# A change to a kernel

A Trainium2 kernel in Tile for eight cores. Each change is traced through the code before it is run; then its result is given, and at the end why.

## The inputs

From the reference program:

~~~python
kernel_name = 'mk_seq_preln_d1_jaxref_r4_ae2892'
~~~

The reference program's inputs, by name, type and shape, before any split over the cores:

~~~text
L0_attn_x: bfloat16 [16, 1024, 256]
L0_attn_W_omega: bfloat16 [256, 256]
L0_attn_b_omega: bfloat16 [256]
L0_attn_log_scale: bfloat16 [256]
L0_attn_ln_gamma: bfloat16 [1024]
L0_attn_ln_beta: bfloat16 [1024]
L0_attn_W1: bfloat16 [512, 1024]
L0_attn_b1: bfloat16 [512]
L0_attn_W2: bfloat16 [256, 512]
L0_attn_b2: bfloat16 [256]
L0_ffn_W1: bfloat16 [1024, 256]
L0_ffn_b1: bfloat16 [1024]
L0_ffn_W2: bfloat16 [256, 1024]
L0_ffn_b2: bfloat16 [256]
~~~

## The kernel

This version passes the check below.

~~~python
import numpy as np
import ml_dtypes
import concourse.bass as bass
import concourse.tile as tile
from concourse import mybir
from concourse.libnrt import (
    PhysicalAddress,
    get_dma_mask_from_physical,
    logical_to_physical_core_id,
)
BF = mybir.dt.bfloat16
F32 = mybir.dt.float32
I32 = mybir.dt.int32
I16 = mybir.dt.int16
ACT = mybir.ActivationFunctionType
ALU = mybir.AluOpType
PSUM = bass.MemoryType.PSUM
S = 1024
D = 256
EPS = 1e-5
TURN = 65536.0
SIN_SCALE = float(np.float32(2 * np.pi / TURN * (1 - 4e-7)))
CORES = 8
GROUPS = [
    (0, 0, 256),
    (0, 256, 384),
    (0, 640, 384),
    (1, 0, 384),
    (1, 384, 384),
    (1, 768, 128),
    (1, 896, 128),
]
def input_shard_spec():
    every = ("core_a", "core_b", "hbm")
    return {
        "L0_attn_x": (every, None, None),
        "L0_attn_W1": (("core_a", "core_b"), None),
        "L0_attn_b1": (("core_a", "core_b"),),
        "L0_attn_ln_beta": ("hbm",),
        "L0_attn_W2": (every, None),
    }
def kernel(tc, ins, outs):
    nc = tc.nc
    out = outs[0]
    x = ins["L0_attn_x"]
    v, s, g, pe = nc.vector, nc.scalar, nc.gpsimd, nc.tensor
    pos = np.arange(1, S + 1, dtype=np.float64)
    ps = 1.0 / np.sqrt(pos)
    rows_np = np.stack([np.sqrt((pos - 1) / pos), ps]).astype(np.float32)
    tok = np.stack(
        [np.sqrt(pos) / 1024, ps / 1024, ps * ps / 1024, np.sqrt(pos), ps, ps], axis=-1
    )
    tok_np = np.concatenate(
        [tok[t0 : t0 + n].reshape(128, n // 128, 6) for _, t0, n in GROUPS], axis=1
    ).astype(np.float32)
    col0 = np.cumsum([0] + [n // 128 for _, _, n in GROUPS]).tolist()
    rows_d = nc.inline_tensor(rows_np, name="rows_c")
    tok_d = nc.inline_tensor(tok_np, name="tok_c")
    id_d = nc.inline_tensor(np.eye(128, dtype=ml_dtypes.bfloat16), name="ident_c")
    from contextlib import ExitStack
    with ExitStack() as st:
        cp = st.enter_context(tc.tile_pool(name="consts", bufs=1))
        wn = st.enter_context(tc.tile_pool(name="wnat", bufs=1))
        sp = st.enter_context(tc.tile_pool(name="work", bufs=2))
        sm = st.enter_context(tc.tile_pool(name="small", bufs=3))
        po = st.enter_context(tc.tile_pool(name="outp", bufs=1))
        pmm = st.enter_context(tc.tile_pool(name="pmm", bufs=3, space=PSUM))
        ptr = st.enter_context(tc.tile_pool(name="ptr", bufs=1, space=PSUM))
        ptk = st.enter_context(tc.tile_pool(name="ptk", bufs=2, space=PSUM))
        pom = st.enter_context(tc.tile_pool(name="pom", bufs=2, space=PSUM))
        xt = {}
        def load_x(gi, eng):
            b, t0, n = GROUPS[gi]
            k = n // 128
            t = cp.tile([128, k, D], BF, name=f"x{gi}")
            eng.dma_start(
                out=t[:], in_=x[b, t0 : t0 + n, :].rearrange("(p i) d -> p i d", p=128)
            )
            xt[gi] = t
        ident = cp.tile([128, 128], BF, name="ident")
        ratio = cp.tile([128, S], F32, name="ratio")
        btab = cp.tile([128, 2, S], F32, name="btab")
        tokc = cp.tile([128, 16, 6], F32, name="tokc")
        vrow = wn.tile([20, 128], BF, name="vrow")
        f_n = wn.tile([128, 2, 256], BF, name="f_n")
        wo_n = wn.tile([128, 2, 256], BF, name="wo_n")
        w1_n = wn.tile([128, 2, 512], BF, name="w1_n")
        w2_n = wn.tile([32, 512], BF, name="w2_n")
        b1_c = wn.tile([128, 1], BF, name="b1_c")
        def colvec(name, k, eng):
            t = wn.tile([128, k], BF, name=f"cv_{name}")
            eng.dma_start(out=t[:], in_=ins[name].rearrange("(k p) -> p k", p=128))
            return t
        load_x(0, nc.sync)
        nc.sync.dma_start(out=tokc[:], in_=tok_d[:, :, :])
        s.dma_start(out=wo_n[:], in_=ins["L0_attn_W_omega"].rearrange("(h p) d -> p h d", p=128))
        ls_c = colvec("L0_attn_log_scale", 2, s)
        bo_c = colvec("L0_attn_b_omega", 2, s)
        nc.sync.dma_start(out=ident[:], in_=id_d[:, :])
        nc.sync.dma_start(
            out=btab[:, 1, :256], in_=rows_d[1:2, :256].partition_broadcast(128)
        )
        pid = nc.sync.partition_id()
        half = pid % 2
        nc.sync.dma_start(
            out=f_n[:, 0, :], in_=ins["L0_ffn_W1"][bass.ds(pid * 128, 128), :]
        )
        nc.sync.dma_start(
            out=f_n[:, 1, :].rearrange("p (h k) -> p h k", h=2),
            in_=ins["L0_ffn_W2"].rearrange("(h p) k -> p h k", p=128)[
                :, :, bass.ds(pid * 128, 128)
            ],
        )
        for q in range(2):
            hq = half if q == 0 else 1 - half
            nc.sync.dma_start(
                out=w1_n[:, q, :], in_=ins["L0_attn_W1"][:, bass.ds(hq * 512, 512)]
            )
            nc.sync.dma_start(
                out=vrow[4 * q : 4 * q + 4, :],
                in_=ins["L0_attn_ln_gamma"].rearrange("(k p) -> k p", p=128)[bass.ds(hq * 4, 4), :],
            )
        g.dma_start(
            out=vrow[8:12, :], in_=ins["L0_attn_ln_beta"].rearrange("(k p) -> k p", p=128)
        )
        g.dma_start(
            out=vrow[12:20, :], in_=ins["L0_ffn_b1"].rearrange("(k p) -> k p", p=128)
        )
        g.dma_start(out=b1_c[:], in_=ins["L0_attn_b1"].rearrange("(p o) -> p o", o=1))
        load_x(1, nc.sync)
        nc.sync.dma_start(out=w2_n[:], in_=ins["L0_attn_W2"][:, :])
        load_x(2, nc.sync)
        nc.sync.dma_start(out=ratio[:, :256], in_=rows_d[0:1, :256].partition_broadcast(128))
        nc.sync.dma_start(
            out=btab[:, 1, 256:], in_=rows_d[1:2, 256:].partition_broadcast(128)
        )
        b2r = cp.tile([128, 256], BF, name="b2r")
        nc.sync.dma_start(out=b2r[:], in_=ins["L0_attn_b2"][:].partition_broadcast(128))
        nc.sync.dma_start(out=ratio[:, 256:], in_=rows_d[0:1, 256:].partition_broadcast(128))
        fb2r = cp.tile([128, 256], BF, name="fb2r")
        nc.sync.dma_start(out=fb2r[:], in_=ins["L0_ffn_b2"][:].partition_broadcast(128))
        for gi in range(3, len(GROUPS)):
            load_x(gi, nc.sync)
        ones_b = cp.tile([128, 1], BF, name="ones_b")
        v.memset(ones_b[:], 1.0)
        ones_f = cp.tile([128, 128], F32, name="ones_f")
        v.memset(ones_f[:], 1.0)
        halfpi = cp.tile([128, 1], F32, name="halfpi")
        v.memset(halfpi[:], float(np.pi / 2))
        mhalf = cp.tile([128, 16], F32, name="mhalf")
        v.memset(mhalf[:], -0.5)
        w = {}
        els = cp.tile([128, 2], F32, name="els")
        bvec = cp.tile([128, 2], F32, name="bvec")
        W2O, AW, F1O, F2O, BW = 516, 644, 0, 256, 512
        pay = cp.tile([128, AW], BF, name="pay")
        payb = cp.tile([128, BW], BF, name="payb")
        wcat = cp.tile([128, CORES, AW], BF, name="wcat")
        fcat = cp.tile([128, CORES, BW], BF, name="fcat")
        def transpose_blocks(dst_evac, blocks, width):
            t = pmm.tile([128, 1024], BF, name="tr", tag="mm")
            for off, n, src in blocks:
                pe.transpose(t[:, off : off + n], src, ident[:n, :n])
            dst_evac(t[:, :width])
        g.memset(pay[:, 514:516], 0.0)
        dummy = wn.tile([128, 2], F32, name="dummy")
        def prep_vec():
            s.activation(dummy[:, 0:1], halfpi[:], ACT.Exp)
            s.activation(els[:], ls_c[:], ACT.Exp)
            v.tensor_scalar(
                out=els[:], in0=els[:], scalar1=float(TURN / (2 * np.pi)), scalar2=None,
                op0=ALU.mult,
            )
            v.tensor_tensor(out=bvec[:], in0=els[:], in1=bo_c[:], op=ALU.mult)
        def prep_btab(a, b):
            for h in range(2):
                g.tensor_scalar(
                    out=btab[:, h, a:b], in0=btab[:, 1, a:b], scalar1=bvec[:, h : h + 1],
                    scalar2=0.0, op0=ALU.mult, op1=ALU.add,
                )
        def prep_wo():
            wo_s = wn.tile([128, 2, 256], BF, name="wo_s")
            for h in range(2):
                v.tensor_scalar(
                    out=wo_s[:, h, :], in0=wo_n[:, h, :], scalar1=els[:, h : h + 1],
                    scalar2=None, op0=ALU.mult,
                )
            woT = cp.tile([128, 2, 256], BF, name="woT")
            transpose_blocks(
                lambda p: s.copy(out=woT[:].rearrange("p a b -> p (a b)"), in_=p),
                [
                    (kd * 256 + e * 128, 128, wo_s[:, e, kd * 128 : (kd + 1) * 128])
                    for kd in range(2)
                    for e in range(2)
                ],
                512,
            )
            w["woT"] = woT
        vec = cp.tile([128, 20], F32, name="vec")
        vecb = cp.tile([128, 20], BF, name="vecb")
        w1T = wn.tile([128, 1024], BF, name="w1T")
        ps1 = {}
        def prep_w1_tr():
            t = pmm.tile([128, 1024], BF, name="tr", tag="mm")
            pe.transpose(t[:, :20], vrow[:], ident[:20, :20])
            v.tensor_copy(out=vec[:], in_=t[:, :20])
            v.tensor_copy(out=vecb[:], in_=t[:, :20])
        def prep_w1_half(q, e):
            transpose_blocks(
                lambda p: e(out=w1T[:, q * 512 : (q + 1) * 512], in_=p),
                [(k * 128, 128, w1_n[:, q, k * 128 : (k + 1) * 128]) for k in range(4)],
                512,
            )
        def prep_w2_tr():
            transpose_blocks(
                lambda p: s.copy(out=pay[:, W2O:], in_=p),
                [(k * 32, 32, w2_n[:, k * 128 : (k + 1) * 128]) for k in range(4)],
                128,
            )
        def prep_w1_mean():
            gm = wn.tile([128, 8], BF, name="gm")
            v.tensor_scalar(
                out=gm[:], in0=vec[:, 0:8], scalar1=1.0 / 1024, scalar2=None, op0=ALU.mult
            )
            t = pmm.tile([128, 512], F32, name="mps", tag="mm")
            for k in range(8):
                pe.matmul(
                    t[:, :128], gm[:, k : k + 1].to_broadcast([128, 128]),
                    w1T[:, k * 128 : (k + 1) * 128], start=k == 0, stop=k == 7,
                )
            u = pmm.tile([128, 512], F32, name="cps", tag="mm")
            for k in range(4):
                pe.matmul(
                    u[:, 0:1], w1T[:, k * 128 : (k + 1) * 128], vecb[:, 8 + k : 9 + k],
                    start=k == 0, stop=k == 3,
                )
            ps1["mean"], ps1["c"] = t, u
        def prep_w1():
            for k in range(4):
                v.scalar_tensor_tensor(
                    out=pay[:, k * 128 : (k + 1) * 128], in0=w1T[:, k * 128 : (k + 1) * 128],
                    scalar=vec[:, k : k + 1], in1=ps1["mean"][:, :128],
                    op0=ALU.mult, op1=ALU.subtract,
                )
            c = wn.tile([128, 1], F32, name="chalf")
            v.scalar_tensor_tensor(
                out=c[:], in0=b1_c[:], scalar=0.5, in1=ps1["c"][:, 0:1],
                op0=ALU.mult, op1=ALU.add,
            )
            v.tensor_copy(out=pay[:, 512:513], in_=c[:])
            v.tensor_tensor(
                out=pay[:, 513:514], in0=c[:], in1=pay[:, 512:513], op=ALU.subtract
            )
        asum = wn.tile([128, 2], F32, name="asum")
        part = wn.tile([1, 2], F32, name="part")
        parts = wn.tile([1, CORES, 2], F32, name="parts")
        fq = wn.tile([128, 2, 256], BF, name="fq")
        def prep_abs():
            for q in range(2):
                v.tensor_reduce(
                    out=asum[:, q : q + 1], in_=f_n[:, q, :], axis=mybir.AxisListType.X,
                    op=ALU.add, apply_absolute_value=True,
                )
            t = ptr.tile([128, 16], F32, name="aps", tag="tr")
            pe.matmul(t[0:1, 0:2], ones_f[:, 0:1], asum[:], start=True, stop=True)
            v.tensor_copy(out=part[:], in_=t[0:1, 0:2])
            inc = cc.remote_dma_broadcast_einops(
                parts[:], part[:], remote_sem=cc.sems[NG + 1], repeat="R p f -> S p R f"
            )
            cc.wait_inc(cc.sems[NG + 1], inc, acquire=[parts[:]])
        def prep_quant():
            aps_ = pmm.tile([128, 512], F32, name="aps2", tag="mm")
            aps = aps_[:, :16]
            pe.matmul(
                aps, ones_f[0:1, :], parts[:].rearrange("p r f -> p (r f)"),
                start=True, stop=True,
            )
            tot = wn.tile([128, 2], F32, name="tot")
            v.tensor_reduce(
                out=tot[:], in_=aps.rearrange("p (r f) -> p f r", f=2),
                axis=mybir.AxisListType.X, op=ALU.add,
            )
            th = wn.tile([128, 4], F32, name="th")
            c = 0.5 / float(1024 * 256)
            for q, sg in enumerate((1.0, -1.0)):
                v.tensor_scalar(
                    out=th[:, 2 * q : 2 * q + 2], in0=tot[:], scalar1=sg * c,
                    scalar2=sg * 0.5 * EPS, op0=ALU.mult, op1=ALU.add,
                )
            lo = wn.tile([128, 2, 256], BF, name="qlo")
            hi = wn.tile([128, 2, 256], BF, name="qhi")
            for q in range(2):
                v.tensor_scalar(
                    out=hi[:, q, :], in0=f_n[:, q, :], scalar1=th[:, q : q + 1], scalar2=None,
                    op0=ALU.is_gt,
                )
                v.tensor_scalar(
                    out=lo[:, q, :], in0=f_n[:, q, :], scalar1=th[:, 2 + q : 3 + q],
                    scalar2=None, op0=ALU.is_lt,
                )
            v.tensor_tensor(out=fq[:], in0=hi[:], in1=lo[:], op=ALU.subtract)
        def prep_f_tr():
            transpose_blocks(
                lambda p: s.copy(out=payb[:], in_=p),
                [(q * 128, 128, fq[:, q // 2, (q % 2) * 128 :][:, :128]) for q in range(4)],
                512,
            )
        def gather(dst, src, sem):
            inc = cc.remote_dma_broadcast_einops(
                dst[:], src[:], remote_sem=sem, repeat="R p f -> S p R f"
            )
            cc.wait_inc(sem, inc, acquire=[dst[:]])
        def warm(n):
            t = ptk.tile([128, 512], F32, name="warm", tag="tk")
            for _ in range(n):
                pe.matmul(
                    t[:], w["woT"][:, 0, :128], w["woT"][:].rearrange("p a b -> p (a b)"),
                    start=True, stop=True,
                )
        def prep_bias():
            ca = wn.tile([128, 2, 4], F32, name="ca")
            cv = wcat[:].rearrange("p (m two) f -> p two m f", two=2)
            for q in range(2):
                v.tensor_tensor(
                    out=ca[:, q, :], in0=cv[:, q, :, 512], in1=cv[:, q, :, 513], op=ALU.add
                )
            c1 = cp.tile([128, 4], F32, name="c1")
            v.tensor_tensor(out=c1[:], in0=ca[:, 0, :], in1=ca[:, 1, :], op=ALU.add)
            w["c1"] = c1
            w["fb1"] = vec[:, 12:20]
        G = {gi: {} for gi in range(len(GROUPS))}
        NG = len(GROUPS)
        LAST = NG - 1
        def dims(gi):
            b, t0, N = GROUPS[gi]
            return t0, N, N // 128, col0[gi]
        lnt = cp.tile([128, 8, 16], F32, name="lnt")
        junk = wn.tile([128, 2, D], BF, name="junk")
        sums = cp.tile([128, 2, 16], F32, name="sums")
        def ln_views(gi):
            t0, N, k, i0 = dims(gi)
            names = ("ve", "rstd", "rp", "nmean", "r1", "nb2", "v1", "var")
            G[gi].update({n: lnt[:, j, i0 : i0 + k] for j, n in enumerate(names)})
        def a_ln(gi):
            t0, N, k, i0 = dims(gi)
            xg = xt[gi]
            bst = sm.tile([128, 4, 6], F32, name="bst", tag="bst")
            mv = sm.tile([128, 4, 2], F32, name="mv", tag="mv")
            for i in range(k):
                v.bn_stats(out=bst[:, i, :], in_=xg[:, i, :])
            for i in range(k):
                v.bn_aggr(out=mv[:, i, :], in_=bst[:, i, :])
            ln_views(gi)
            q = G[gi]
            q["var"] = mv[:, :k, 1]
            g.tensor_scalar(out=q["ve"], in0=q["var"], scalar1=1.0, scalar2=EPS, op0=ALU.mult, op1=ALU.add)
            g.tensor_tensor(out=q["rstd"], in0=q["ve"], in1=mhalf[:, :k], op=ALU.pow)
            v.tensor_scalar(out=q["nmean"], in0=mv[:, :k, 0], scalar1=-1.0, scalar2=None, op0=ALU.mult)
        def ln_cols(i0, i1, e):
            ve, rstd, rp, nmean, r1, nb2, v1, var = (lnt[:, j, i0:i1] for j in range(8))
            e.tensor_tensor(out=rp, in0=rstd, in1=tokc[:, i0:i1, 4], op=ALU.mult)
        def ln_rest(gi0, gi1):
            i0, i1 = col0[gi0], col0[gi1]
            ve, rstd, rp, nmean, r1, nb2, v1, var = (lnt[:, j, i0:i1] for j in range(8))
            if gi1 - gi0 == 1:
                var = G[gi0]["var"]
            g.tensor_scalar(out=r1, in0=rstd, scalar1=1.0, scalar2=1.0, op0=ALU.mult, op1=ALU.add)
            g.tensor_tensor(out=nb2, in0=nmean, in1=rstd, op=ALU.mult)
            g.tensor_tensor(out=v1, in0=rstd, in1=rstd, op=ALU.mult)
            g.tensor_tensor(out=v1, in0=v1, in1=var, op=ALU.mult)
            g.tensor_scalar(out=v1, in0=v1, scalar1=0.25, scalar2=EPS, op0=ALU.mult, op1=ALU.add)
        def ln_sums(gi, i):
            c = col0[gi] + i
            s.activation(junk[:, 0, :], xt[gi][:, i, :], ACT.Copy, accum_out=sums[:, 0, c : c + 1])
            s.activation(junk[:, 1, :], xt[gi][:, i, :], ACT.Square, accum_out=sums[:, 1, c : c + 1])
        def ln_batch(gi0, gi1):
            i0, i1 = col0[gi0], col0[gi1]
            for gi in range(gi0, gi1):
                ln_views(gi)
            ve, rstd, rp, nmean, r1, nb2, v1, var = (lnt[:, j, i0:i1] for j in range(8))
            g.tensor_scalar(
                out=nmean, in0=sums[:, 0, i0:i1], scalar1=-1.0 / D, scalar2=0.0,
                op0=ALU.mult, op1=ALU.add,
            )
            g.tensor_tensor(out=r1, in0=nmean, in1=nmean, op=ALU.mult)
            g.tensor_scalar(
                out=ve, in0=sums[:, 1, i0:i1], scalar1=1.0 / D, scalar2=0.0,
                op0=ALU.mult, op1=ALU.add,
            )
            g.tensor_tensor(out=var, in0=ve, in1=r1, op=ALU.subtract)
            g.tensor_scalar(out=var, in0=var, scalar1=0.0, scalar2=0.0, op0=ALU.max, op1=ALU.add)
            g.tensor_scalar(out=ve, in0=var, scalar1=1.0, scalar2=EPS, op0=ALU.mult, op1=ALU.add)
            g.tensor_tensor(out=rstd, in0=ve, in1=mhalf[:, : i1 - i0], op=ALU.pow)
            ln_cols(i0, i1, g)
            ln_rest(gi0, gi1)
        def a_xp(gi):
            t0, N, k, i0 = dims(gi)
            xg, q = xt[gi], G[gi]
            e = v if gi < 1 else g
            if gi < 3:
                ln_cols(i0, i0 + k, e)
            xp = sp.tile([128, 4, D], BF, name="xp", tag="xp", bufs=2)
            for i in range(k):
                e.tensor_scalar(
                    out=xp[:, i, :], in0=xg[:, i, :], scalar1=q["nmean"][:, i : i + 1],
                    scalar2=q["rp"][:, i : i + 1], op0=ALU.add, op1=ALU.mult,
                )
            q["xp"] = xp
        def a_xres(gi):
            t0, N, k, i0 = dims(gi)
            xg, q = xt[gi], G[gi]
            xres = sp.tile([128, 4, D], BF, name="xres", tag="xres", bufs=3)
            for i in range(k):
                g.tensor_scalar(
                    out=xres[:, i, :], in0=xg[:, i, :], scalar1=q["r1"][:, i : i + 1],
                    scalar2=q["nb2"][:, i : i + 1], op0=ALU.mult, op1=ALU.add,
                )
                g.tensor_tensor(out=xres[:, i, :], in0=xres[:, i, :], in1=b2r[:], op=ALU.add)
            q["xres"] = xres
        def a_tr(gi):
            t0, N, k, i0 = dims(gi)
            xp = G[gi]["xp"]
            xpT = sp.tile([128, 2, 512], BF, name="xpT", tag="xpT")
            tp = ptr.tile([128, 2, 512], BF, name="tp", tag="tr")
            for i in range(k):
                for h in range(2):
                    pe.transpose(
                        tp[:, h, i * 128 : (i + 1) * 128], xp[:, i, h * 128 : (h + 1) * 128], ident[:]
                    )
            s.copy(
                out=xpT[:, :, :N].rearrange("f h (p i) -> f h i p", i=k),
                in_=tp[:, :, :N].rearrange("f h (i p) -> f h i p", i=k),
            )
            G[gi]["xpT"] = xpT
        def a_om(gi, h):
            t0, N, k, i0 = dims(gi)
            xpT = G[gi]["xpT"]
            if h == 0:
                G[gi]["phi"] = sp.tile([128, 2, 512], I32, name="phi", tag="phi")
            phi = G[gi]["phi"]
            if True:
                om = pom.tile([128, 512], F32, name="om", tag="om")
                for kd in range(2):
                    pe.matmul(
                        om[:, :N], w["woT"][:, kd, h * 128 : (h + 1) * 128], xpT[:, kd, :N],
                        start=kd == 0, stop=kd == 1,
                    )
                G[gi]["om", h] = om
        def a_scan(gi):
            t0, N, k, i0 = dims(gi)
            phi = G[gi]["phi"]
            for h in range(2):
                om = G[gi]["om", h]
                init = 0.0
                if t0:
                    pN = GROUPS[gi - 1][2]
                    init = G[gi - 1]["phi"][:, h, pN - 1 : pN]
                v.tensor_tensor_scan(
                    phi[:, h, :N], btab[:, h, t0 : t0 + N], om[:, :N], init, ALU.add, ALU.add
                )
        def a_ab(gi):
            t0, N, k, i0 = dims(gi)
            phi = G[gi]["phi"]
            low = phi[:].bitcast(I16).rearrange("p h (n two) -> p h n two", two=2)[:, :, :N, 0]
            ab = sp.tile([128, 2, 512], F32, name="ab", tag="ab", bufs=1)
            s.activation(ab[:, :, :N], low, ACT.Abs)
            G[gi].update(ab=ab, low=low)
        def a_cs(gi):
            t0, N, k, i0 = dims(gi)
            cs = sp.tile([128, 2, 2, 512], BF, name="cs", tag="cs")
            s.activation(cs[:, 0, :, :N], G[gi]["ab"][:, :, :N], ACT.Sin, scale=-SIN_SCALE, bias=halfpi[:])
            s.activation(cs[:, 1, :, :N], G[gi]["low"], ACT.Sin, scale=SIN_SCALE)
            G[gi]["cs"] = cs
        def a_cm(gi):
            t0, N, k, i0 = dims(gi)
            cs, xpT = G[gi]["cs"], G[gi]["xpT"]
            cm = sp.tile([128, 2, 2, 512], BF, name="cm", tag="cm")
            for j in range(2):
                (g if j and gi != LAST else v).tensor_tensor(
                    out=cm[:, j, :, :N], in0=cs[:, j, :, :N], in1=xpT[:, :, :N], op=ALU.mult
                )
            G[gi]["cm"] = cm
            G[gi]["Y"] = sp.tile([128, 2, 2, 512], BF, name="Y", tag="Y")
            G[gi]["Y2"] = sp.tile([128, 2, 2, 512], BF, name="Y2", tag="Y2", bufs=1)
        def a_y(gi, j):
            t0, N, k, i0 = dims(gi)
            cm, Y = G[gi]["cm"], G[gi]["Y"]
            for h in range(2):
                init = 0.0
                if t0:
                    pN = GROUPS[gi - 1][2]
                    init = G[gi - 1]["Y"][:, j, h, pN - 1 : pN]
                v.tensor_tensor_scan(
                    Y[:, j, h, :N], ratio[:, t0 : t0 + N], cm[:, j, h, :N], init, ALU.mult, ALU.add
                )
        def a_y2(gi, j):
            t0, N, k, i0 = dims(gi)
            s.activation(G[gi]["Y2"][:, j, :, :N], G[gi]["Y"][:, j, :, :N], ACT.Square)
        def a_ret(gi):
            t0, N, k, i0 = dims(gi)
            Y, cs = G[gi]["Y"], G[gi]["cs"]
            m1 = sp.tile([128, 2, 2, 512], BF, name="m1", tag="m1", bufs=1)
            m2 = sp.tile([128, 2, 2, 512], BF, name="m2", tag="m2", bufs=1)
            R = sp.tile([128, 2, 2, 512], BF, name="R", tag="R")
            f = lambda t: t.rearrange("p a b n -> p (a b) n")
            v.tensor_tensor(
                out=f(m1[:])[:, :, :N], in0=f(Y[:])[:, :, :N], in1=f(cs[:])[:, :, :N], op=ALU.mult
            )
            g.tensor_tensor(out=R[:, 0, :, :N], in0=m1[:, 0, :, :N], in1=m1[:, 1, :, :N], op=ALU.add)
            for j in range(2):
                v.tensor_tensor(
                    out=m2[:, j, :, :N], in0=Y[:, 1 - j, :, :N], in1=cs[:, j, :, :N], op=ALU.mult
                )
            v.tensor_tensor(out=R[:, 1, :, :N], in0=m2[:, 0, :, :N], in1=m2[:, 1, :, :N], op=ALU.subtract)
            G[gi]["R"] = R
        def a_stat(gi):
            t0, N, k, i0 = dims(gi)
            q = G[gi]
            cm, R, Y2 = q["cm"], q["R"], q["Y2"]
            ss = ptr.tile([128, 4, 4], F32, name="ss", tag="tr")
            for c, src in ((0, cm), (1, R), (2, Y2)):
                for i in range(k):
                    sl = slice(i, N, k)
                    for u in range(4):
                        pe.matmul(
                            ss[:, i, c : c + 1], src[:, u // 2, u % 2, sl], ones_b[:],
                            start=u == 0, stop=u == 3,
                        )
            q["ss"] = ss
        def a_var(gi):
            t0, N, k, i0 = dims(gi)
            q = G[gi]
            ss = q["ss"]
            sb = sm.tile([128, 4, 8], F32, name="sb", tag="sb")
            v.tensor_tensor(out=sb[:, :k, 0:3], in0=ss[:, :k, 0:3], in1=tokc[:, i0 : i0 + k, 0:3], op=ALU.mult)
            v.tensor_tensor(out=sb[:, :k, 3], in0=sb[:, :k, 0], in1=sb[:, :k, 1], op=ALU.add)
            v.tensor_tensor(out=sb[:, :k, 5], in0=sb[:, :k, 2], in1=q["v1"], op=ALU.add)
            v.tensor_tensor(out=sb[:, :k, 4], in0=sb[:, :k, 3], in1=sb[:, :k, 3], op=ALU.mult)
            v.tensor_tensor(out=sb[:, :k, 5], in0=sb[:, :k, 5], in1=sb[:, :k, 4], op=ALU.subtract)
            g.tensor_tensor(out=sb[:, :k, 6], in0=sb[:, :k, 5], in1=mhalf[:, :k], op=ALU.pow)
            AB = sm.tile([128, 4, 2], BF, name="AB", tag="AB")
            for j in range(2):
                g.tensor_tensor(
                    out=AB[:, :k, j], in0=sb[:, :k, 6], in1=tokc[:, i0 : i0 + k, 3 + j], op=ALU.mult
                )
            q["AB"] = AB
        def a_rows(gi):
            t0, N, k, i0 = dims(gi)
            AB = G[gi]["AB"]
            rows = sp.tile([128, 2, 512], BF, name="rows", tag="rows", bufs=1)
            for j in range(2):
                rp_ = pmm.tile([128, 512], F32, name="rowp", tag="mm")
                for i in range(k):
                    pe.matmul(
                        rp_[:, i * 128 : (i + 1) * 128],
                        AB[:, i, j : j + 1].to_broadcast([128, 128]), ident[:],
                        start=True, stop=True,
                    )
                s.copy(
                    out=rows[:, j, :N].rearrange("f (p i) -> f i p", i=k),
                    in_=rp_[:, :N].rearrange("f (i p) -> f i p", i=k),
                )
            G[gi]["rows"] = rows
        def a_cx(gi):
            t0, N, k, i0 = dims(gi)
            q = G[gi]
            rows = q["rows"]
            cx = sp.tile([128, 8, 512], BF, name="cx", tag="cx", bufs=2)
            for j, src in enumerate((q["cm"], q["R"])):
                v.tensor_tensor(
                    out=cx[:, 4 * j : 4 * j + 4, :N],
                    in0=src[:].rearrange("p a b n -> p (a b) n")[:, :, :N],
                    in1=rows[:, j : j + 1, :N].to_broadcast([128, 4, N]), op=ALU.mult,
                )
            q["cx"] = cx
        def m_w1(gi, m):
            t0, N, k, i0 = dims(gi)
            cx = G[gi]["cx"]
            if m == 0:
                G[gi]["h1"] = sp.tile([128, 4, 512], BF, name="h1", tag="h1", bufs=1)
            h1 = G[gi]["h1"]
            z = pmm.tile([128, 512], F32, name="z", tag="mm")
            for kk in range(8):
                pe.matmul(
                    z[:, :N], wcat[:, 2 * m + kk // 4, (kk % 4) * 128 :][:, :128], cx[:, kk, :N],
                    start=kk == 0, stop=kk == 7,
                )
            s.activation(h1[:, m, :N], z[:, :N], ACT.Gelu, bias=w["c1"][:, m : m + 1])
        def m_w2(gi):
            t0, N, k, i0 = dims(gi)
            q = G[gi]
            h1, xres = q["h1"], q["xres"]
            x1 = sp.tile([128, 4, D], BF, name="x1", tag="x1")
            bst = sm.tile([128, 4, 6], F32, name="bst2", tag="bst2")
            mv = sm.tile([128, 4, 2], F32, name="mv2", tag="mv2")
            for p in range((k + 1) // 2):
                e = min(2 * p + 2, k)
                z = ptk.tile([128, 2, 256], F32, name="zt", tag="tk")
                for i in range(2 * p, e):
                    u = i - 2 * p
                    for kk in range(4):
                        pe.matmul(
                            z[:, u, :], h1[:, kk, i:N:k], wcat[:, :, W2O + kk * 32 : W2O + (kk + 1) * 32],
                            start=kk == 0, stop=kk == 3,
                        )
                v.tensor_tensor(
                    out=x1[:, 2 * p : e, :], in0=z[:, : e - 2 * p, :], in1=xres[:, 2 * p : e, :],
                    op=ALU.add,
                )
            for i in range(k):
                v.bn_stats(out=bst[:, i, :], in_=x1[:, i, :])
            for i in range(k):
                v.bn_aggr(out=mv[:, i, :], in_=bst[:, i, :])
            sc = sm.tile([128, 3, 4], F32, name="sc2", tag="sc2")
            ve, rstd, nmean = (sc[:, j, :k] for j in range(3))
            g.tensor_scalar(out=ve, in0=mv[:, :k, 1], scalar1=1.0, scalar2=EPS, op0=ALU.mult, op1=ALU.add)
            g.tensor_tensor(out=rstd, in0=ve, in1=mhalf[:, :k], op=ALU.pow)
            v.tensor_scalar(out=nmean, in0=mv[:, :k, 0], scalar1=-1.0, scalar2=None, op0=ALU.mult)
            q.update(x1=x1, rstd2=rstd, nmean2=nmean)
        def m_xn(gi):
            t0, N, k, i0 = dims(gi)
            q = G[gi]
            xn = sp.tile([128, 4, D], BF, name="xn", tag="xn", bufs=1)
            for i in range(k):
                (v if gi == LAST else g).tensor_scalar(
                    out=xn[:, i, :], in0=q["x1"][:, i, :], scalar1=q["nmean2"][:, i : i + 1],
                    scalar2=q["rstd2"][:, i : i + 1], op0=ALU.add, op1=ALU.mult,
                )
            q["xn"] = xn
        def m_x1b(gi):
            t0, N, k, i0 = dims(gi)
            q = G[gi]
            x1b = sp.tile([128, 4, D], BF, name="x1b", tag="x1b")
            for i in range(k):
                g.tensor_tensor(out=x1b[:, i, :], in0=q["x1"][:, i, :], in1=fb2r[:], op=ALU.add)
            q["x1b"] = x1b
        def m_tr(gi):
            t0, N, k, i0 = dims(gi)
            xn = G[gi]["xn"]
            xnT = sp.tile([128, 2, 512], BF, name="xnT", tag="xnT")
            tp = ptr.tile([128, 2, 512], BF, name="tp2", tag="tr")
            for i in range(k):
                for h in range(2):
                    pe.transpose(
                        tp[:, h, i * 128 : (i + 1) * 128], xn[:, i, h * 128 : (h + 1) * 128], ident[:]
                    )
            s.copy(out=xnT[:, :, :N], in_=tp[:, :, :N])
            G[gi]["xnT"] = xnT
        def m_f1(gi, part):
            t0, N, k, i0 = dims(gi)
            xnT = G[gi]["xnT"]
            if "hf" not in G[gi]:
                G[gi]["hf"] = sp.tile([128, 8, 512], BF, name="hf", tag="hf", bufs=1)
                G[gi]["o"] = po.tile([128, k, D], BF, name=f"o{gi}")
            hf = G[gi]["hf"]
            for m in part:
                z = pmm.tile([128, 512], F32, name="zf", tag="mm")
                for kd in range(2):
                    pe.matmul(
                        z[:, :N], fcat[:, m, F1O + kd * 128 : F1O + (kd + 1) * 128], xnT[:, kd, :N],
                        start=kd == 0, stop=kd == 1,
                    )
                s.activation(hf[:, m, :N], z[:, :N], ACT.Relu, bias=w["fb1"][:, m : m + 1])
        def m_f2(gi, part):
            t0, N, k, i0 = dims(gi)
            q = G[gi]
            hf, o, x1b = q["hf"], q["o"], q["x1b"]
            a, b = part * k // 2, (part + 1) * k // 2
            if a == b:
                return
            z = ptk.tile([128, 2, 256], F32, name="zo", tag="tk")
            for i in range(a, b):
                for kk in range(8):
                    pe.matmul(
                        z[:, i - a, :], hf[:, kk, i * 128 : (i + 1) * 128], fcat[:, kk, F2O:BW],
                        start=kk == 0, stop=kk == 7,
                    )
            v.tensor_tensor(out=o[:, a:b, :], in0=z[:, : b - a, :], in1=x1b[:, a:b, :], op=ALU.add)
        recv = [
            nc.dram_tensor(f"rv{gi}", [CORES - 1, n, D], BF)
            for gi, (_, _, n) in enumerate(GROUPS)
        ]
        with tc.collective(
            replica_groups=[list(range(CORES))],
            shared_outs=[wcat[:], fcat[:], parts[:]] + [r[:, :, :] for r in recv],
            sems=len(GROUPS) + 3,
        ) as cc, tc.manual_schedule():
            def arms():
                for arm in tc.SwitchCoreId([mybir.EngineType.Pool], n=512):
                    lg = arm.logical
                    base = lg - lg % CORES
                    node = arm.node_id_4 & 1
                    root = logical_to_physical_core_id(base, node, trn_type="TRN2")
                    yield arm, base, lg % CORES, node, root
            def send(gi):
                o = G[gi]["o"]
                b, t0, N = GROUPS[gi]
                nc.sync.dma_start(
                    out=out[b, t0 : t0 + N, :].rearrange("(p i) d -> p i d", p=128), in_=o[:]
                )
                for arm, base, r, node, root in arms():
                    if r:
                        pa = PhysicalAddress.from_phys(root, node_id=arm.node_id_4)
                        cc.remote_dma(
                            recv[gi][r - 1].rearrange("(p i) d -> p i d", p=128), o[:], remote_sem=cc.sems[gi],
                            pid=pa.pnc, routing_id=pa.rid,
                            dma_engine_mask=get_dma_mask_from_physical(arm.pa.phys, root),
                        )
            def collect(gi):
                b, t0, N = GROUPS[gi]
                for arm, base, r, node, root in arms():
                    if r == 0:
                        total = 0
                        for q in range(1, CORES):
                            src = logical_to_physical_core_id(base + q, node, trn_type="TRN2")
                            total += bin(get_dma_mask_from_physical(src, root)).count("1")
                        cc.wait_entry_barrier(synchronizes=[recv[gi][:, :, :]])
                        cc.wait_inc(cc.sems[gi], total, acquire=[recv[gi][:, :, :]])
                with tc.If(pid == 0):
                    for c in range(0, N, 128):
                        nc.sync.dma_start(
                            out=out[2 + b :: 2, t0 + c : t0 + c + 128, :].rearrange("q n d -> q (n d)"),
                            in_=recv[gi][:, c : c + 128, :].rearrange("q n d -> q (n d)"),
                        )
            def has(i):
                return 0 <= i < NG
            def period(i, skip=False):
                F, M = has(i), has(i - 1)
                P1, P2, P3 = (has(i + j) for j in (1, 2, 3))
                if not P1:
                    if F:
                        m_w1(i, 0)
                    if M:
                        m_tr(i - 1)
                    if F:
                        m_w1(i, 1)
                        m_w1(i, 2)
                        m_w1(i, 3)
                    if M:
                        m_f1(i - 1, (0, 1))
                    if F:
                        m_w2(i)
                        m_xn(i)
                    if M:
                        m_f1(i - 1, (2, 3, 4, 5, 6, 7))
                        m_f2(i - 1, 0)
                        m_f2(i - 1, 1)
                    if F:
                        m_x1b(i)
                    if has(i - 2):
                        collect(i - 2)
                    if M:
                        send(i - 1)
                    return
                if not skip:
                    a_cm(i + 1)
                m_w1(i, 0)
                if P2:
                    a_tr(i + 2)
                if M:
                    m_xn(i - 1)
                a_y(i + 1, 0)
                m_w1(i, 1)
                a_y(i + 1, 1)
                if P2:
                    a_om(i + 2, 0)
                    a_om(i + 2, 1)
                if M:
                    m_tr(i - 1)
                a_y2(i + 1, 0)
                a_ret(i + 1)
                m_w1(i, 2)
                a_y2(i + 1, 1)
                if M:
                    m_f1(i - 1, (0, 1))
                if P2:
                    a_scan(i + 2)
                a_stat(i + 1)
                if M:
                    m_x1b(i - 1)
                a_var(i + 1)
                m_w1(i, 3)
                if i == 0:
                    ln_rest(2, 3)
                    ln_batch(3, 4)
                    for gi in range(4, NG):
                        for u in range(int(gi == 4), GROUPS[gi][2] // 128):
                            ln_sums(gi, u)
                if i == 1:
                    ln_batch(4, NG)
                if P2:
                    a_ab(i + 2)
                if M:
                    m_f1(i - 1, (2, 3))
                a_xres(i + 1)
                a_rows(i + 1)
                a_cx(i + 1)
                if M:
                    m_f1(i - 1, (4, 5, 6, 7))
                m_w2(i)
                if P2:
                    a_cs(i + 2)
                if P3:
                    a_xp(i + 3)
                if M:
                    m_f2(i - 1, 0)
                if has(i - 2):
                    collect(i - 2)
                if M:
                    m_f2(i - 1, 1)
                    send(i - 1)
                if not has(i + 2):
                    m_xn(i)
                    m_x1b(i)
            a_ln(0)
            prep_vec()
            prep_wo()
            prep_btab(0, 256)
            a_xp(0)
            a_tr(0)
            s.activation(dummy[:, 1:2], halfpi[:], ACT.Sin)
            a_om(0, 0)
            a_om(0, 1)
            prep_abs()
            a_scan(0)
            prep_w1_tr()
            prep_w1_half(0, s.copy)
            a_ab(0)
            a_cs(0)
            prep_w1_half(1, v.tensor_copy)
            a_ln(1)
            a_xp(1)
            prep_w2_tr()
            prep_w1_mean()
            a_ln(2)
            prep_w1()
            gather(wcat, pay, cc.sems[NG])
            a_cm(0)
            ln_rest(0, 1)
            a_tr(1)
            prep_btab(256, S)
            a_y(0, 0)
            a_y(0, 1)
            a_om(1, 0)
            a_om(1, 1)
            a_y2(0, 0)
            a_y2(0, 1)
            a_ret(0)
            a_scan(1)
            a_xp(2)
            for i in range(3):
                ln_sums(3, i)
            ln_sums(4, 0)
            warm(5)
            a_stat(0)
            a_var(0)
            a_ab(1)
            prep_quant()
            warm(5)
            a_rows(0)
            a_xres(0)
            a_cs(1)
            prep_f_tr()
            gather(fcat, payb, cc.sems[NG + 2])
            warm(3)
            a_cx(0)
            a_cm(1)
            ln_rest(1, 2)
            prep_bias()
            period(0, skip=True)
            for i in range(1, NG + 1):
                period(i)
            collect(NG - 1)
~~~

## The check

Each version is built for the chip and then run in the instruction-level simulator with its race detector on. The run must end, and the outputs must be finite and agree with the reference within bounds. A version can fail by a data race, a semaphore race, a deadlock, NaN or inf, wrong values, a read of memory that it has not written, or a refusal by the build. The simulator fills memory that was never written with NaN and refuses most reads of bytes that still belong to an earlier tile. Tile gives a tile its slot at its first write; tiles of one tag take their slots in the order in which the code first writes them, while other ready work may be reordered; a deadlock over slots is found when the kernel is built.

## Change 1, to the kernel above

~~~diff
--- before.py
+++ after.py
@@ -362,13 +362,9 @@
         def ln_rest(gi0, gi1):
             i0, i1 = col0[gi0], col0[gi1]
             ve, rstd, rp, nmean, r1, nb2, v1, var = (lnt[:, j, i0:i1] for j in range(8))
-            if gi1 - gi0 == 1:
-                var = G[gi0]["var"]
             g.tensor_scalar(out=r1, in0=rstd, scalar1=1.0, scalar2=1.0, op0=ALU.mult, op1=ALU.add)
             g.tensor_tensor(out=nb2, in0=nmean, in1=rstd, op=ALU.mult)
             g.tensor_tensor(out=v1, in0=rstd, in1=rstd, op=ALU.mult)
-            g.tensor_tensor(out=v1, in0=v1, in1=var, op=ALU.mult)
-            g.tensor_scalar(out=v1, in0=v1, scalar1=0.25, scalar2=EPS, op0=ALU.mult, op1=ALU.add)
         def ln_sums(gi, i):
             c = col0[gi] + i
             s.activation(junk[:, 0, :], xt[gi][:, i, :], ACT.Copy, accum_out=sums[:, 0, c : c + 1])
@@ -383,16 +379,13 @@
                 op0=ALU.mult, op1=ALU.add,
             )
             g.tensor_tensor(out=r1, in0=nmean, in1=nmean, op=ALU.mult)
-            g.tensor_scalar(
-                out=ve, in0=sums[:, 1, i0:i1], scalar1=1.0 / D, scalar2=0.0,
-                op0=ALU.mult, op1=ALU.add,
-            )
-            g.tensor_tensor(out=var, in0=ve, in1=r1, op=ALU.subtract)
-            g.tensor_scalar(out=var, in0=var, scalar1=0.0, scalar2=0.0, op0=ALU.max, op1=ALU.add)
-            g.tensor_scalar(out=ve, in0=var, scalar1=1.0, scalar2=EPS, op0=ALU.mult, op1=ALU.add)
+            g.scalar_tensor_tensor(
+                out=var, in0=sums[:, 1, i0:i1], scalar=1.0 / D, in1=r1,
+                op0=ALU.mult, op1=ALU.subtract,
+            )
+            g.tensor_scalar(out=ve, in0=var, scalar1=0.0, scalar2=EPS, op0=ALU.max, op1=ALU.add)
             g.tensor_tensor(out=rstd, in0=ve, in1=mhalf[:, : i1 - i0], op=ALU.pow)
             ln_cols(i0, i1, g)
-            ln_rest(gi0, gi1)
         def a_xp(gi):
             t0, N, k, i0 = dims(gi)
             xg, q = xt[gi], G[gi]
@@ -411,11 +404,10 @@
             xg, q = xt[gi], G[gi]
             xres = sp.tile([128, 4, D], BF, name="xres", tag="xres", bufs=3)
             for i in range(k):
-                g.tensor_scalar(
-                    out=xres[:, i, :], in0=xg[:, i, :], scalar1=q["r1"][:, i : i + 1],
-                    scalar2=q["nb2"][:, i : i + 1], op0=ALU.mult, op1=ALU.add,
-                )
-                g.tensor_tensor(out=xres[:, i, :], in0=xres[:, i, :], in1=b2r[:], op=ALU.add)
+                g.scalar_tensor_tensor(
+                    out=xres[:, i, :], in0=xg[:, i, :], scalar=q["r1"][:, i : i + 1],
+                    in1=b2r[:], op0=ALU.mult, op1=ALU.add,
+                )
             q["xres"] = xres
         def a_tr(gi):
             t0, N, k, i0 = dims(gi)
@@ -446,10 +438,10 @@
                         start=kd == 0, stop=kd == 1,
                     )
                 G[gi]["om", h] = om
-        def a_scan(gi):
+        def a_scan(gi, hs=(0, 1)):
             t0, N, k, i0 = dims(gi)
             phi = G[gi]["phi"]
-            for h in range(2):
+            for h in hs:
                 om = G[gi]["om", h]
                 init = 0.0
                 if t0:
@@ -534,9 +526,15 @@
             sb = sm.tile([128, 4, 8], F32, name="sb", tag="sb")
             v.tensor_tensor(out=sb[:, :k, 0:3], in0=ss[:, :k, 0:3], in1=tokc[:, i0 : i0 + k, 0:3], op=ALU.mult)
             v.tensor_tensor(out=sb[:, :k, 3], in0=sb[:, :k, 0], in1=sb[:, :k, 1], op=ALU.add)
-            v.tensor_tensor(out=sb[:, :k, 5], in0=sb[:, :k, 2], in1=q["v1"], op=ALU.add)
+            v.scalar_tensor_tensor(
+                out=sb[:, :k, 5], in0=q["v1"], scalar=-0.25 * EPS, in1=sb[:, :k, 2],
+                op0=ALU.mult, op1=ALU.add,
+            )
             v.tensor_tensor(out=sb[:, :k, 4], in0=sb[:, :k, 3], in1=sb[:, :k, 3], op=ALU.mult)
-            v.tensor_tensor(out=sb[:, :k, 5], in0=sb[:, :k, 5], in1=sb[:, :k, 4], op=ALU.subtract)
+            v.scalar_tensor_tensor(
+                out=sb[:, :k, 5], in0=sb[:, :k, 5], scalar=0.25 + EPS, in1=sb[:, :k, 4],
+                op0=ALU.add, op1=ALU.subtract,
+            )
             g.tensor_tensor(out=sb[:, :k, 6], in0=sb[:, :k, 5], in1=mhalf[:, :k], op=ALU.pow)
             AB = sm.tile([128, 4, 2], BF, name="AB", tag="AB")
             for j in range(2):
@@ -603,10 +601,11 @@
                             z[:, u, :], h1[:, kk, i:N:k], wcat[:, :, W2O + kk * 32 : W2O + (kk + 1) * 32],
                             start=kk == 0, stop=kk == 3,
                         )
-                v.tensor_tensor(
-                    out=x1[:, 2 * p : e, :], in0=z[:, : e - 2 * p, :], in1=xres[:, 2 * p : e, :],
-                    op=ALU.add,
-                )
+                for i in range(2 * p, e):
+                    v.scalar_tensor_tensor(
+                        out=x1[:, i, :], in0=z[:, i - 2 * p, :], scalar=q["nb2"][:, i : i + 1],
+                        in1=xres[:, i, :], op0=ALU.add, op1=ALU.add,
+                    )
             for i in range(k):
                 v.bn_stats(out=bst[:, i, :], in_=x1[:, i, :])
             for i in range(k):
@@ -755,53 +754,62 @@
                 if not skip:
                     a_cm(i + 1)
                 m_w1(i, 0)
-                if P2:
-                    a_tr(i + 2)
+                if i == 0:
+                    a_tr(2)
                 if M:
                     m_xn(i - 1)
                 a_y(i + 1, 0)
                 m_w1(i, 1)
                 a_y(i + 1, 1)
-                if P2:
-                    a_om(i + 2, 0)
-                    a_om(i + 2, 1)
-                if M:
-                    m_tr(i - 1)
+                if i == 0:
+                    a_om(2, 0)
+                    a_om(2, 1)
+                    ln_batch(3, 4)
                 a_y2(i + 1, 0)
                 a_ret(i + 1)
                 m_w1(i, 2)
+                if M:
+                    m_tr(i - 1)
                 a_y2(i + 1, 1)
+                if P3:
+                    a_xp(i + 3)
+                if i == 0:
+                    for u in range(1, GROUPS[4][2] // 128):
+                        ln_sums(4, u)
+                m_w1(i, 3)
                 if M:
                     m_f1(i - 1, (0, 1))
-                if P2:
-                    a_scan(i + 2)
+                if i == 0:
+                    a_scan(2, (0,))
                 a_stat(i + 1)
+                a_var(i + 1)
+                if i == 0:
+                    a_scan(2, (1,))
                 if M:
                     m_x1b(i - 1)
-                a_var(i + 1)
-                m_w1(i, 3)
-                if i == 0:
-                    ln_rest(2, 3)
-                    ln_batch(3, 4)
-                    for gi in range(4, NG):
-                        for u in range(int(gi == 4), GROUPS[gi][2] // 128):
-                            ln_sums(gi, u)
-                if i == 1:
-                    ln_batch(4, NG)
+                    m_f1(i - 1, (2, 3))
+                if P3:
+                    a_tr(i + 3)
+                    a_om(i + 3, 0)
+                    a_om(i + 3, 1)
+                a_rows(i + 1)
+                if M and P3:
+                    a_scan(i + 3)
+                a_cx(i + 1)
+                ln_rest(i + 2, i + 3) if P2 else None
+                a_xres(i + 1)
+                m_w2(i)
+                if M:
+                    m_f1(i - 1, (4, 5, 6, 7))
                 if P2:
                     a_ab(i + 2)
-                if M:
-                    m_f1(i - 1, (2, 3))
-                a_xres(i + 1)
-                a_rows(i + 1)
-                a_cx(i + 1)
-                if M:
-                    m_f1(i - 1, (4, 5, 6, 7))
-                m_w2(i)
-                if P2:
                     a_cs(i + 2)
-                if P3:
-                    a_xp(i + 3)
+                if i == 0:
+                    a_scan(3)
+                    for gi in range(5, NG):
+                        for u in range(GROUPS[gi][2] // 128):
+                            ln_sums(gi, u)
+                    ln_batch(4, NG)
                 if M:
                     m_f2(i - 1, 0)
                 if has(i - 2):
~~~

### Trace

1. The hunks in order.
- `ln_rest`: drops the `var` lookup and the last two `v1` operations, so `lnt` row 6 ends as rstd².
- `ln_batch`: variance by one `g.scalar_tensor_tensor`, clamp and EPS fused; the `ln_rest` call is gone.
- `a_xres`: one `g.scalar_tensor_tensor` with `r1` and `b2r`; `nb2` leaves it.
- `a_scan`: a `hs` argument chooses the halves.
- `a_var`: two `v.scalar_tensor_tensor` on `sb` column 5.
- `m_w2`: per-`i` `v.scalar_tensor_tensor` on PSUM `z`, adding `nb2` and `xres`.
- `period`: reorders the work. `a_tr`, `a_om` and `a_scan` run one group further ahead (`i + 3`), and `ln_rest(i + 2, i + 3)` runs in each period where `P2` is true. It touches tags `xp`, `xpT`, `phi`, `om`, `tr`, `mm`, `tk`, `xn`, among others.

2. Algebra of `v1`. The old value was 0.25·var·rstd² + EPS, with rstd² = 1/(var+EPS). Since var·rstd² = 1 − EPS·rstd², it equals 0.25 + EPS − 0.25·EPS·rstd². The new `a_var` computes `q["v1"]`·(−0.25·EPS) + `sb[...,2]`, then adds `0.25 + EPS` and subtracts column 4. The sum is identical up to rounding. Column 4 is written between the two, before its read. The in-place output has the same access pattern as `in0`, so each element is read where it is written.

3. Algebra of the batch statistics. `var = sums/D − r1`, where `r1` is nmean² from the line above, and `ve = max(var,0)+EPS`. That is the old clamp followed by EPS. Does anyone still read an unclamped `var`? `ln_rest` only unpacks it now, and no printed reader remains. `r1` is scratch here and gets overwritten by `ln_rest` later; its order against the variance instruction is a tracked write-after-read on `lnt`.

4. Residual. Old: x·r1 + nb2 + b2. New: `xres` = x·r1 + b2, and `m_w2` gives z + nb2 + xres. The sum is the same; the bf16 rounding point moves slightly. In `m_w2`, `z[:, i - 2*p, :]` is [128,256] fp32 in PSUM, the only PSUM tensor input, and `xres[:, i, :]` is in SBUF. The Trainium skill's PSUM page limits VectorE to one PSUM tensor input, and pointer scalars do not count. For k=3, p=1 covers i=2, u=0; every row of `x1` up to k is written before `bn_stats`.

5. Operand rule for `g.scalar_tensor_tensor`. All inputs are in SBUF: `sums`/`r1` [128,3] or [128,5], and `xg[:, i, :]`/`b2r` [128,256] with an fp32 [128,1] scalar. No PSUM is involved. All operands start at partition 0. The Trainium skill does not say whether this opcode is accepted on GpSimd; beside `g.dma_start`, the printed lines show only `g.tensor_scalar`, `g.tensor_tensor` and `g.memset`. This remains a residual risk, not a finding.

6. Who writes `r1`, `nb2`, `v1` before their reads? Group 0: `ln_rest(0, 1)`, then `a_var(0)`. Group 1: `ln_rest(1, 2)` before `period(0)`, then `a_var(1)` there. Group 2: `ln_rest(2,3)` in period 0, `a_var(2)` in period 1. Group 3: `ln_rest(3,4)` in period 1, after `ln_batch(3, 4)` in period 0. Group 6: `ln_rest(6,7)` in period 4 (P2 true), `a_var(6)` in period 5; `col0` has 8 entries, so index 7 exists. `m_w2(i)` reads `nb2` later still. All are written before the read.

7. Statistics order. `ln_batch(3,4)` needs sums of group 3: `for i in range(3): ln_sums(3, i)` precedes period 0. `a_xp(3)` follows the batch in period 0. `ln_batch(4, NG)` covers columns 11 to 15: group 4 u=0 before period 0, u=1,2 mid-period, groups 5 and 6 just above the batch. `a_xp(4)` is in period 1. Five columns, all written.

8. `xp` and `xpT`, two slots each. Period 0 writes xp(3) over xp(1), whose reader `a_tr(1)` ran before. xpT(2) takes slot 0 from xpT(0), last read by `a_cm(0)`. xpT(3) takes slot 1 from xpT(1): is `a_cm(1)` done? It is written before `period(0, skip=True)`. Period 1: xpT(4) takes xpT(2)'s slot; `a_cm(2)` opens the period. Period 3: xpT(6) over xpT(4), `a_cm(4)` at its head. The slots turn over in order.

9. `phi`, two slots. Period 0: phi(2) over phi(0), whose last readers `a_cs(0)` and `a_scan(1)` are earlier. Then `a_ab(2)`, `a_cs(2)`, and `a_scan(3)` writes phi(3) over phi(1), whose last reader is `a_scan(2,(1,))`. Group 3 has t0=0, so its init is 0.0. Period 1: `a_scan(4)` takes phi(2)'s slot after `a_cs(2)`, reading phi(3) for init. Only then come `a_ab(3)` and `a_cs(3)`. Period 2: phi(5) over phi(3), already consumed. Period 3: phi(6) over phi(4), consumed in period 2; `a_ab(6)` comes in period 4. No scan is skipped: `M and P3` holds for i=1,2,3.

10. `om`, two slots. om(2,0) and om(2,1) are filled, then released by the two `a_scan(2, ...)` halves, before `a_om(3, 0)`. Could the split scan trap a PE wait? PE meets `a_stat(1)` between them, and beside the constant `ones_b` that needs only `R`, `Y2`, `cm` and the `tr` slot. VectorE passes `a_scan(2,(0,))` first, then `a_var(1)`, after PE's statistics. om(3,*) are held until `a_scan(3)`, ahead of `a_om(4,0)`. No cycle.

11. `tr`, a single slot. Period 1: tp2 from `m_tr(0)`, copied out by ScalarE; then `ss` in `a_stat(2)`, read by `a_var(2)`; then tp in `a_tr(4)`, copied. Each tile's last reader is written before the next tile's first write. In period 0, tp of `a_tr(2)` follows `ss` of group 0, which `a_var(0)` has read.

12. Remaining tags. `xn` has one slot: `m_xn(i-1)` then `m_tr(i-1)`; in period 5 `m_xn(5)` at the end follows `m_tr(4)`. `hf`: parts (0,1), (2,3), (4..7), all before `m_f2`. `tk`: `zt` from `m_w2` is drained per pair before `zo`. `mm` tiles are evacuated where created. `cs(i+2)` replaces cs(i), whose `a_ret(i)` was a period earlier. `h1` is freed by `m_w2(i)`, before `m_w1(i+1,0)`. `rows` is read by `a_cx` before the next `a_rows`.

13. Semaphores: no `cc` line changes, and the order of `collect` and `send` is kept. Period 6 and later are untouched.

14. Weighing. Every moved read has its writer earlier, and every slot is released before it is retaken, so a pass is forecast. The riskiest new access is xpT(3) in period 0, closed by `a_cm(1)` ahead of `period(0, skip=True)`. The remaining doubt is a build refusal of `g.scalar_tensor_tensor`, which no printed line supports.

Verdict before the run: it passes the check (chance of passing: 82 in 100).

### Result

The version was refused by the build.

~~~text
ValueError: I-464: Engine Pool is invalid for TensorScalarPtr instruction. Must be DVE. A scalar_tensor_tensor runs only on the Vector engine (DVE), and the compiler refuses the program. Use nc.vector.scalar_tensor_tensor
~~~

## Trying a fix

The message refuses a `TensorScalarPtr` instruction on engine Pool: a `scalar_tensor_tensor` runs only on the Vector engine. In the printed kernel `g` is `nc.gpsimd`, and change 1 set the fault off at two places: the variance in `ln_batch` and the residual in `a_xres`. The message names neither line, so both need mending. Steps 5 and 14 left this open as a risk only. A repair that keeps the fusion has to issue the fused operation on an engine that accepts it, with `r1` ready before each read. Using `v` at both places does this and keeps the fusion, whereas splitting on `g` would undo it. The other uses, in `a_var` and `m_w2`, are already on `v`.

~~~diff
--- before.py
+++ after.py
@@ -380,5 +380,5 @@
             )
             g.tensor_tensor(out=r1, in0=nmean, in1=nmean, op=ALU.mult)
-            g.scalar_tensor_tensor(
+            v.scalar_tensor_tensor(
                 out=var, in0=sums[:, 1, i0:i1], scalar=1.0 / D, in1=r1,
                 op0=ALU.mult, op1=ALU.subtract,
@@ -405,5 +405,5 @@
             xres = sp.tile([128, 4, D], BF, name="xres", tag="xres", bufs=3)
             for i in range(k):
-                g.scalar_tensor_tensor(
+                v.scalar_tensor_tensor(
                     out=xres[:, i, :], in0=xg[:, i, :], scalar=q["r1"][:, i : i + 1],
                     in1=b2r[:], op0=ALU.mult, op1=ALU.add,
~~~

Both refused instructions now sit on VectorE, with all operands in SBUF from partition 0. New dependencies run from Pool to VectorE through `r1` and back through `var`, and from ScalarE to VectorE through `sums`; each writer is written before its reader, so no cycle over engines or slots appears. The refusal may have hidden another fault in the reordered periods or a rounding difference from the later addition of `nb2`. The slots and the algebra hold on a recount, so a pass is likely. Chance of passing: 88 in 100.

The patched version passed the check.

The run confirms that the build accepts both calls on `v` and that the reordered periods pass, though not on a chip. The patch cures the fault for the check and keeps the fusion. It gives up running this work on Pool beside VectorE's. Neither hunk was tested alone. "The other uses, in `a_var` and `m_w2`" leaves out two in `prep_w1`, also on `v`.

## Why change 1 failed

The deciding rule is the one that the build's message states. It ties the opcode to an engine, so shapes, partitions and memory spaces do not matter, and either of the two calls is enough for a refusal. The kernel before the change was protected by its choice of opcodes: its `g` arithmetic uses `g.tensor_scalar` and `g.tensor_tensor`, and its two `scalar_tensor_tensor` calls, both in `prep_w1`, are on `v`.

On a chip. The build refuses this version, so no program exists and nothing reaches a chip.

The trace in hindsight. Step 5 reached the exact place, checked memory space, shapes and start partitions, and left the opcode "a residual risk, not a finding". Step 14 named the refusal as the remaining doubt but forecast a pass with no ground for the opcode's legality on Pool, and that verdict was wrong.

The printed code held a warning that step 5 used only by half. It listed `g` opcodes already in use, but did not add that both `scalar_tensor_tensor` calls of the passing kernel are on `v`. The two Pool calls were a new pairing of opcode and engine with no precedent. That is evidence, not proof; the message settles it.

Step 12 is also loose: "`mm` tiles are evacuated where created" fails for `ps1["mean"]` and `ps1["c"]`, made in `prep_w1_mean` and read in `prep_w1`. Those lines did not change. Step 13's "Period 6 and later are untouched" holds only for the printed branch of `period`: the `m_w2(6)` that period 6 calls has a changed body.

The algebra of steps 2 to 4 and the slot orders of steps 8 to 11 hold on recount. The patched version keeps both and passed.

To carry over. When a change fuses two Pool operations into one, check that the fused opcode exists on Pool as well as its operands; `scalar_tensor_tensor` is accepted only on the Vector engine.
